# A change to a kernel

A Trainium2 kernel in Tile. Each change is traced through the code before it is run; then its result is given, and at the end why.

## The inputs

From the reference program:

~~~python
kernel_name = 'mk_sandwich_d2_jaxref_r8_7ec8b8'
~~~

The reference program's inputs, by name, type and shape:

~~~text
L0_attn_x: float32 [16, 256, 128]
L0_attn_in_proj_w: float32 [128, 512]
L0_attn_conv_w: float32 [256, 4]
L0_attn_conv_b: float32 [256]
L0_attn_x_proj_w: float32 [256, 40]
L0_attn_dt_proj_w: float32 [8, 256]
L0_attn_dt_proj_b: float32 [256]
L0_attn_A_log: float32 [256, 16]
L0_attn_D_param: float32 [256]
L0_attn_out_proj_w: float32 [256, 128]
L0_ffn_wq: float32 [128, 128]
L0_ffn_bq: float32 [128]
L0_ffn_wk: float32 [128, 128]
L0_ffn_bk: float32 [128]
L0_ffn_wv: float32 [128, 128]
L0_ffn_bv: float32 [128]
L0_ffn_wo: float32 [128, 128]
L0_ffn_bo: float32 [128]
L0_ffn_ln1_g: float32 [128]
L0_ffn_ln1_b: float32 [128]
L0_ffn_ln2_g: float32 [128]
L0_ffn_ln2_b: float32 [128]
L0_ffn_wr: float32 [128, 8]
L0_ffn_w1: float32 [8, 128, 512]
L0_ffn_b1: float32 [8, 512]
L0_ffn_w2: float32 [8, 512, 128]
L0_ffn_b2: float32 [8, 128]
L1_attn_W_qkv: float32 [128, 384]
L1_attn_b_qkv: float32 [384]
L1_attn_W_out: float32 [128, 128]
L1_attn_b_out: float32 [128]
L1_ffn_wqkv: float32 [2, 128, 1536]
L1_ffn_q_scale: float32 [2, 64]
L1_ffn_k_scale: float32 [2, 64]
L1_ffn_wo: float32 [2, 512, 128]
L1_ffn_ln_g: float32 [2, 128]
L1_ffn_ln_b: float32 [2, 128]
L1_ffn_w1: float32 [2, 128, 682]
L1_ffn_b1: float32 [2, 682]
L1_ffn_w2: float32 [2, 341, 128]
L1_ffn_b2: float32 [2, 128]
~~~

## The kernel

This version passes the check below. Parts that the changes do not touch are left out, as marked.

~~~python
from contextlib import ExitStack
import numpy as np
import concourse.bass as bass
import concourse.tile as tile
from concourse import mybir
from concourse._compat import with_exitstack
F32 = mybir.dt.float32
F32R = mybir.dt.float32r
BF16 = mybir.dt.bfloat16
I32 = mybir.dt.int32
AF = mybir.ActivationFunctionType
ALU = mybir.AluOpType
AX = mybir.AxisListType
PSUM = bass.MemoryType.PSUM
EPS = 1e-5
def host_constants():
    c = {}
    p = np.arange(128)
    sel8 = np.zeros((128, 8, 128), np.float32)
    for gi in range(8):
        for col in range(128):
            sel8[:, gi, col] = ((p % 64) // 8 == gi) & ((p % 8) == col // 16)
    c["c_sel8"] = sel8
    selT = np.zeros((128, 4, 32), np.float32)
    for j in range(4):
        selT[p, j, j * 8 + p // 16] = 1.0
    c["c_selT"] = selT
    c["c_ident"] = np.eye(128, dtype=np.float32)
    c["c_iota8"] = np.tile(np.arange(8, dtype=np.float32), (128, 1))
    sc0 = np.ones((128, 16, 5), np.float32)
    sc0[:, :, 0] = 0.0
    c["c_scan0"] = sc0
    c["c_off2"] = np.tile(np.array([[1, -1], [0, 1023]], np.float32), (128, 1, 1))
    sB = np.zeros((128, 2, 128), np.float32)
    for i in range(2):
        for col in range(128):
            sB[8 + 16 * i + col % 16, i, col] = sB[72 + 16 * i + col % 16, i, col] = 1.0
    c["c_selB"] = sB
    c["c_bd4"] = np.where((p[:, None] % 32) // 8 == np.arange(32)[None, :] // 8, 0.0, -1e30).astype(np.float32)
    o2 = np.zeros((128, 32), np.float32)
    o2[0:64, 0] = o2[64:128, 1] = 1.0
    c["c_ones2"] = o2
    c["c_zero"] = np.zeros((128, 256), np.float32)
    c["c_slot"] = (p[:, None] + 128 * np.arange(8)[None, :]).astype(np.float32)
    c["c_tri"] = np.triu(np.ones((128, 128), np.float32), 1)
    c["c_bd"] = (p[:, None] // 8 == np.arange(16)[None, :]).astype(np.float32)
    lm = np.full((128, 384), -1e30, np.float32)
    q, k = np.arange(128)[:, None], np.arange(256)[None, :]
    def ok(qi):
        win = qi // 64
        return (k <= qi) & (qi <= k + 64) & (k // 64 <= win) & (k // 64 >= win - 1)
# ... lines 52 to 54 left out
    c["c_lmask2"] = np.ascontiguousarray(lm2)
    f = np.float32
    half = np.arange(0, 64, 2, dtype=f)
    inv = (f(1.0) / np.power(f(10000.0), half / f(64))).astype(f)
    tt = np.arange(256, dtype=f)
    fr = tt[:, None] * inv[None, :]
    fr = np.concatenate([fr, fr], axis=-1)
    base = (half + f(0.4 * 64)) / f(1.4 * 64)
    sc = np.power(base[None, :], ((tt - f(128)) / f(32))[:, None])
    sc = np.concatenate([sc, sc], axis=-1)
    sg = np.where(np.arange(64) < 32, f(-1), f(1))[None, :]
    cos, sin = np.cos(fr), np.sin(fr) * sg
    rot = np.stack([cos * sc, sin * sc, cos / sc, sin / sc], axis=1).astype(f)
    rt = np.tile(rot.reshape(256, 2, 2, 64).transpose(3, 1, 2, 0), (2, 1, 1, 1))
    c["c_rotT"] = np.ascontiguousarray(rt)
# ... lines 70 to 77 left out
def sandwich_kernel(ctx, tc, t, stages=(1, 2, 3, 4, 5), NU=8):
    nc = tc.nc
    V, A, G, T, S = nc.vector, nc.scalar, nc.gpsimd, nc.tensor, nc.sync
    C = 1024
    per = ctx.enter_context(tc.tile_pool(name="per", bufs=1))
    dram = ctx.enter_context(tc.tile_pool(name="dram", bufs=1, space=bass.MemoryType.DRAM))
    def ldc(pool, name, shape, src, eng=None):
        x = pool.tile(shape, F32, tag=name, name=name)
        (eng or S).dma_start(x, src)
        return x
    def column(pool, name, src):
        return ldc(pool, name, [128, 1], src.rearrange("(p o) -> p o", o=1))
    A.preload_act_table_set("natural_log_exp_and_others")
    X = per.tile([128, 32, 128], F32, tag="X", name="X")
# ... lines 92 to 95 left out
    LG = per.tile([128, 32, 8], F32, tag="LG", name="LG")
    IX = per.tile([128, 32, 2], F32, tag="IX", name="IX")
    LC = per.tile([128, 32, 2], F32, tag="LC", name="LC")
    MX = per.tile([128, 32, 2], F32, tag="MX", name="MX")
    iot = ldc(per, "iot", [128, 8], t["c_iota8"])
    cnt16 = per.tile([128, 16], F32, tag="cnt16", name="cnt16")
    V.memset(cnt16, 0.0)
    x2d = dram.tile([128, 32, 128], F32, tag="x2d", name="x2d")
    bufs = [dram.tile([8 * C, 128], F32, tag=f"buf{j}", name=f"buf{j}") for j in range(2)]
    ybuf = dram.tile([8 * C, 128], F32, tag="ybuf", name="ybuf")
    scat = []
    def rsqrt_eps(pool, var, n, tag, clip=False, shape=None):
        ve = pool.tile([128, n], F32, tag=tag + "ve", name=tag + "ve")
        if clip:
            vv = ve.rearrange("p (a b c d) -> p a b c d", b=shape[1], c=shape[2], d=shape[3]) if shape else ve
            V.tensor_scalar(vv, var, 1e-24, None, ALU.max)
        else:
            V.tensor_scalar(ve, var, EPS, None, ALU.add)
        y = pool.tile([128, n], F32, tag=tag + "y", name=tag + "y")
        A.activation(y, ve, AF.Ln)
        A.activation(y, y, AF.Exp, scale=-0.5)
        q = pool.tile([128, n], F32, tag=tag + "q", name=tag + "q")
        V.tensor_tensor(q, y, y, ALU.mult)
        V.scalar_tensor_tensor(q, q, -0.5, ve, ALU.mult, ALU.mult)
        r = pool.tile([128, n], F32, tag=tag + "r", name=tag + "r")
        V.scalar_tensor_tensor(r, q, 1.5, y, ALU.add, ALU.mult)
        return r
    def row_stats(pool, srcs, tag):
        n = len(srcs)
        st = pool.tile([128, n, 6], F32, tag=tag + "st", name=tag + "st")
        mv = pool.tile([128, n, 2], F32, tag=tag + "mv", name=tag + "mv")
        for i, s in enumerate(srcs):
            V.bn_stats(st[:, i, :], s)
            V.bn_aggr(mv[:, i, :], st[:, i, :])
        return mv
    def scale_shift(pool, mv, r, n, tag):
        s = pool.tile([128, n], F32, tag=tag + "ss", name=tag + "ss")
        V.scalar_tensor_tensor(s, mv[:, :, 0], -1.0, r, ALU.mult, ALU.mult)
        return s
    def ln_coeffs(pool, srcs, tag):
        mv = row_stats(pool, srcs, tag)
        r = rsqrt_eps(pool, mv[:, :, 1], len(srcs), tag)
        return r, scale_shift(pool, mv, r, len(srcs), tag), mv
    def g_affine(out, in_, scale, shift):
        G.tensor_scalar(out, in_, scale, shift, ALU.mult, ALU.add)
    def transposes(dst, srcs):
        for i, s in enumerate(srcs):
            T.transpose(dst[:, 128 * i:128 * i + 128], s, ident)
    def pipeline(parts):
        steps = sorted(((a + (b - a) * i / n, k) for k, (a, b, n, _) in enumerate(parts) for i in range(n)))
        for _, k in steps:
            next(parts[k][3], None)
        for p in parts:
            assert next(p[3], "end") == "end"
    def phase1():
        with ExitStack() as pc:
            w = pc.enter_context(tc.tile_pool(name="mw", bufs=1))
            psg = pc.enter_context(tc.tile_pool(name="psg", bufs=2, space=PSUM))
            psy = pc.enter_context(tc.tile_pool(name="psy", bufs=1, space=PSUM))
            psm = pc.enter_context(tc.tile_pool(name="psm", bufs=1, space=PSUM))
            pss = pc.enter_context(tc.tile_pool(name="pss", bufs=2, space=PSUM))
            psa = pc.enter_context(tc.tile_pool(name="psa", bufs=2, space=PSUM))
            def ld(name, shape, src, eng=None):
                return ldc(w, name, shape, src, eng)
            def wt(name, shape, dt=F32):
                return w.tile(shape, dt, tag=name, name=name)
            setup = tc.tile_pool(name="mset", bufs=1)
# ... lines 163 to 175 left out
            sel8f = ldc(sp, "sel8f", [128, 8, 128], t["c_sel8"], A)
            sel8 = wt("sel8", [128, 8, 128], F32R)
            V.tensor_copy(sel8, sel8f)
            wc = sp.tile([128, 4, 256], F32, tag="wc", name="wc")
            for k in range(4):
                V.tensor_tensor(wc[:, k, :], inw[:, 0:256], cwb[:, :, k], ALU.mult)
            def split(name, shape, src):
                hi, lo = wt(name + "h", shape, F32R), wt(name + "l", shape, F32R)
                A.copy(hi, src)
                V.tensor_tensor(lo, src, hi, ALU.subtract)
                return hi, lo
            wcs = split("wc", [128, 4, 256], wc)
            wzs = split("wz", [128, 256], inw[:, 256:512])
            dtws = split("dtw", [128, 256], dtw)
            selBf = ldc(sp, "selBf", [128, 2, 128], t["c_selB"])
            selB = wt("selB", [128, 2, 128], F32R)
            V.tensor_copy(selB, selBf)
            zf = ldc(sp, "zf", [128, 256], t["c_zero"])
            pjs = []
            for i in range(2):
                d = wt(f"pj{i}", [128, 512], F32R)
                for q in range(2):
                    V.tensor_copy(d[:, 256 * q:256 * q + 256], zf)
                pjs.append(d)
            pa = psm.tile([128, 512], F32, tag="m", name="pa")
            T.transpose(pa[:, 0:32], alog, ident[0:32, 0:32])
            aneg = wt("aneg", [128, 32])
            A.activation(aneg, pa[:, 0:32], AF.Exp)
            V.tensor_scalar(aneg, aneg, -1.0, None, ALU.mult)
            das = []
            for i in range(3):
                d = wt(f"da{i}", [128, 2, 256])
                G.memset(d, 0.0)
                das.append(d)
            xT, xL = (wt(nm, [128, 2, 259], F32R) for nm in ("xT", "xL"))
            for d in (xT, xL):
                V.tensor_copy(d[:, :, 0:3], zf[:, 0:6].rearrange("p (b t) -> p b t", b=2))
            aw = {nm: ld("aw" + nm, [128, 128], t["L0_ffn_w" + nm], A) for nm in "qkvo"}
            l1g, l1b = column(w, "l1g", t["L0_ffn_ln1_g"]), column(w, "l1b", t["L0_ffn_ln1_b"])
            l2g, l2b = column(w, "l2g", t["L0_ffn_ln2_g"]), column(w, "l2b", t["L0_ffn_ln2_b"])
            bcol = {nm: column(w, "ab" + nm, t["L0_ffn_b" + nm]) for nm in "qkv"}
            bo_bc = ld("bo_bc", [128, 128], t["L0_ffn_bo"].partition_broadcast(128))
            wr = ld("wr", [128, 8], t["L0_ffn_wr"])
            SC = 8 ** -0.5
            pb = psm.tile([128, 512], F32, tag="m", name="pb")
            for i, nm in enumerate("qkv"):
                T.matmul(pb[:, i:i + 1], aw[nm], l1b, start=True, stop=True)
            for i, nm in enumerate("qkv"):
                V.tensor_tensor(bcol[nm], bcol[nm], pb[:, i:i + 1], ALU.add)
            V.tensor_scalar(bcol["q"], bcol["q"], SC, None, ALU.mult)
            V.tensor_scalar(aw["q"], aw["q"], l1g, SC, ALU.mult, ALU.mult)
            V.tensor_scalar(aw["k"], aw["k"], l1g, None, ALU.mult)
            V.tensor_scalar(aw["v"], aw["v"], l1g, None, ALU.mult)
            onesf = wt("onesf", [128, 128])
            V.memset(onesf, 1.0)
            bvx, l2x = sp.tile([128, 128], F32, tag="bvx", name="bvx"), sp.tile([128, 128], F32, tag="l2x", name="l2x")
            V.tensor_scalar(bvx, onesf, bcol["v"], None, ALU.mult)
            V.tensor_scalar(l2x, onesf, l2b, None, ALU.mult)
            pb2 = psa.tile([128, 512], F32, tag="a", name="pb2")
            T.matmul(pb2[:, 0:128], bvx, aw["o"], start=True, stop=True)
            T.matmul(pb2[:, 128:136], l2x, wr, start=True, stop=True)
            V.tensor_tensor(bo_bc, bo_bc, pb2[:, 0:128], ALU.add)
            br_bc = wt("br_bc", [128, 8])
            V.tensor_copy(br_bc, pb2[:, 128:136])
            V.tensor_scalar(wr, wr, l2g, None, ALU.mult)
            Q4fs, K4fs = [], []
            for i in range(2):
                for lst, nm, val in ((Q4fs, "Q4f", 0.0), (K4fs, "K4f", 1.0)):
                    d = wt(f"{nm}{i}", [128, 4, 256])
                    G.memset(d, val)
                    lst.append(d)
            VXs = []
            for i in range(3):
                vx = wt(f"VX{i}", [128, 2, 16, 32])
                G.memset(vx, 0.0)
                G.memset(vx[:, :, :, 8:9], 1.0)
                VXs.append(vx)
            tri = ld("tri", [128, 128], t["c_tri"])
            sc0 = ld("sc0", [128, 16, 5], t["c_scan0"])
            off2 = ld("off2", [128, 2, 2], t["c_off2"])
            zt = wt("zt", [128, 1, 128])
            G.memset(zt, 0.0)
            for b in bufs:
                for q in range(8):
                    S.dma_start(b[C * q:C * q + C, :].rearrange("(p i) d -> p i d", p=128), zt.to_broadcast([128, 8, 128]))
            setup.__exit__(None, None, None)
            fk = pc.enter_context(tc.tile_pool(name="fk", bufs=2))
            ak = pc.enter_context(tc.tile_pool(name="ak", bufs=2))
            sm = pc.enter_context(tc.tile_pool(name="sm", bufs=2))
            nda = [0]
            def ft(name, shape=None, dt=F32, bufs=3):
                return fk.tile(shape or [128, 512], dt, tag="ftmp" if dt == F32 else "ftmpr", bufs=bufs, name=name)
            fronts = {}
            def front(u):
# ... lines 270 to 274 left out
                pT = psm.tile([128, 512], F32, tag="m", name="pT")
                transposes(pT, [xn[:, i, :] for i in range(4)])
                pTb = pT.rearrange("p (b t) -> p b t", b=2)
                A.copy(xT[:, :, 3:259], pTb)
                V.tensor_tensor(xL[:, :, 3:259], pTb, xT[:, :, 3:259], ALU.subtract)
                yield
                xz = fk.tile([128, 4, 512], F32, tag="xz", name="xz")
                for c in range(4):
                    px = psm.tile([128, 2, 256], F32, tag="m", name="px")
                    cs = slice(128 * (c % 2), 128 * (c % 2) + 128)
                    taps = [(wcs, k, slice(k, k + 256)) for k in range(4)] if c < 2 else [(wzs, None, slice(3, 259))]
                    mms = []
                    for (wh, wl), k, ts in taps:
                        wh, wl = (x[:, cs] if k is None else x[:, k, cs] for x in (wh, wl))
                        mms += [(wh, xT[:, :, ts]), (wh, xL[:, :, ts]), (wl, xT[:, :, ts])]
                    for n, (a, b) in enumerate(mms):
                        T.matmul(px, a, b, start=(n == 0), stop=(n == len(mms) - 1))
                    if c < 2:
                        A.activation(xz[:, c, :], px.rearrange("p b t -> p (b t)"), AF.Identity, bias=convb[:, c:c + 1])
                    else:
                        A.copy(xz[:, c, :], px.rearrange("p b t -> p (b t)"))
                    yield
                A.activation(xz, xz, AF.Silu)
                tc.keep_in_program_order(A.preload_act_table_set("natural_log_exp_and_others"))
                pd = psm.tile([128, 512], F32, tag="m", name="pd")
# ... lines 300 to 302 left out
                A.copy(pj[0:40], pd[0:40])
                V.tensor_tensor(pj[64:104], pd[0:40], pj[0:40], ALU.subtract)
                yield
                rep = []
                for i, nm in enumerate("BC"):
                    pb = psm.tile([128, 512], F32, tag="m", name="pb" + nm)
                    T.matmul(pb, selB[:, i, :], pj, start=True, stop=True)
                    rp = fk.tile([128, 512], F32, tag="rep" + nm, name="rep" + nm)
                    A.copy(rp, pb)
                    rep.append(rp)
                    yield
                stk = {}
                for dc in range(2):
                    pe = psm.tile([128, 512], F32, tag="m", name="pe")
                    for n, x in enumerate(dtws):
                        T.matmul(pe, x[:, 128 * dc:128 * dc + 128], pj, start=(n == 0), stop=(n == 1))
                    b = dtb[:, dc:dc + 1]
                    e1, dt = ft("e1"), ft("dt")
                    A.activation(e1, pe, AF.Abs, bias=b)
                    A.activation(dt, pe, AF.Relu, bias=b)
                    A.activation(e1, e1, AF.Exp, scale=-1.0)
                    A.activation(e1, e1, AF.Ln, bias=1.0)
                    G.tensor_tensor(dt, dt, e1, ALU.add)
                    du = ft("du")
                    G.tensor_tensor(du, dt, xz[:, dc, :], ALU.mult)
                    for nm, src in (("t", dt), ("u", du)):
                        for h in range(2):
                            k = fk.tile([128, 512], F32R, tag=f"st{nm}{h}", bufs=2, name=f"st{nm}{h}")
                            r0 = slice(64 * h, 64 * h + 64)
                            A.copy(k[64 * h:64 * h + 64], src[r0])
                            if h == 0:
                                V.tensor_tensor(k[64:128], src[r0], k[0:64], ALU.subtract)
                            else:
                                V.tensor_tensor(k[0:64], src[r0], k[64:128], ALU.subtract)
                            stk[nm, dc, h] = k
                        yield
                fronts[u] = xz, rep, stk
            def loop(u):
                xz, rep, stk = fronts.pop(u)
                Xu = X[:, 4 * u:4 * u + 4, :]
                yg = fk.tile([128, 2, 512], F32, tag="yg", bufs=1, name="yg")
                for dc in range(2):
                    py = psy.tile([128, 512], F32, tag="y", name="py")
                    for j in range(4):
                        hcs = []
                        for ct in range(4):
                            gl = ct * 4 + j
                            g, half, gi = dc * 16 + gl, gl // 8, gl % 8
                            p1 = psg.tile([128, 2, 256], F32, tag="g", name="p1")
# ... lines 352 to 355 left out
                            p2 = psg.tile([128, 512], F32, tag="g", name="p2")
                            T.matmul(p2, sel8[:, gi, :], stk["u", dc, half], start=True, stop=True)
                            hh = fk.tile([128, 512], F32, tag="h", bufs=5, name="hh")
                            V.tensor_tensor(hh, p2, rep[0], ALU.mult)
                            V.tensor_tensor_scan(hh, da.rearrange("p b t -> p (b t)"), hh, 0.0, ALU.mult, ALU.add)
                            G.tensor_tensor(hh, hh, rep[1], ALU.mult)
                            hcs.append(hh)
                            yield
                        for ct in range(4):
# ... lines 365 to 367 left out
                po = psy.tile([128, 4, 128], F32, tag="y", name="po")
# ... lines 369 to 372 left out
                lno = fk.tile([128, 4, 128], F32, tag="h", bufs=5, name="lno")
                for i in range(4):
                    V.tensor_scalar(lno[:, i, :], po[:, i, :], mv[:, i, 0:1], r[:, i:i + 1], ALU.subtract, ALU.mult)
                G.tensor_tensor(Xu, Xu, lno, ALU.add)
            def at(name, shape=None, tag=None, dt=F32, bufs=2):
                return ak.tile(shape or [128, 256], dt, tag=tag or name, bufs=bufs, name=name)
            def pa(name, shape):
                return psa.tile(shape, F32, tag="a", name=name)
            heads = {}
            def attn_qkv(b):
                Q4f, K4f = Q4fs[b % 2], K4fs[b % 2]
                Xb = X[:, 2 * b:2 * b + 2, :]
                r, s, mv = ln_coeffs(sm, [Xb[:, i, :] for i in range(2)], "c")
                v2 = sm.tile([128, 2], F32, tag="v2", name="v2")
                V.tensor_tensor(v2, mv[:, :, 1], r, ALU.mult)
                V.tensor_tensor(v2, v2, r, ALU.mult)
                r1 = rsqrt_eps(sm, v2, 2, "d")
                rr = sm.tile([128, 2, 2], F32, tag="rr", name="rr")
                V.tensor_tensor(rr[:, 0, :], r, r1, ALU.mult)
                V.tensor_tensor(rr[:, 1, :], s, r1, ALU.mult)
                rs = sm.tile([128, 2, 2], F32, tag="rs1", bufs=5, name="rs1")
                V.tensor_copy(rs[:, 0, :], r)
                V.tensor_copy(rs[:, 1, :], s)
                hn = at("hn", [128, 2, 128], "atmp")
                for i in range(2):
                    A.activation(hn[:, i, :], Xb[:, i, :], AF.Identity, scale=rr[:, 0, i:i + 1], bias=rr[:, 1, i:i + 1])
                ph = pa("ph", [128, 256])
                transposes(ph, [hn[:, i, :] for i in range(2)])
                hT = at("hT", None, "atmp")
                A.copy(hT, ph)
                yield
                VX = VXs[b % 3]
                pq = pa("pq", [128, 2, 256])
                xq = at("xq", [128, 2, 256], "xq", bufs=1)
                for i, nm in enumerate("qk"):
                    T.matmul(pq[:, i, :], aw[nm], hT, start=True, stop=True)
                for i, nm in enumerate("qk"):
                    A.activation(xq[:, i, :], pq[:, i, :], AF.Identity, bias=bcol[nm])
                yield
                hi = at("hi", [128, 2, 256], "qhi", F32R, 1)
                lo = at("lo", [128, 2, 256], "qlo", F32R, 1)
                V.tensor_copy(hi, xq)
                V.tensor_tensor(lo, xq, hi, ALU.subtract)
                K4 = at("K4", [128, 4, 256], "K4", F32R, 3)
                Q4 = at("Q4", [128, 4, 256], "Q4", F32R)
                for i, (nm, f, d) in enumerate((("q", Q4f, Q4), ("k", K4f, K4))):
                    sd = dram.tile([16, 3, 8, 256], F32, tag="sd" + nm, bufs=2, name="sd" + nm)
                    for j, x in enumerate((hi, lo, hi) if i == 0 else (hi, hi, lo)):
                        S.dma_start(sd[:, j], x[:, i, :].bitcast(F32))
                    for r_ in range(4):
                        S.dma_start(f[32 * r_:32 * r_ + 24], sd.rearrange("(g r) j d t -> r (j d) g t", r=4)[r_])
                    G.tensor_scalar(d, f, 1.0, 0.0, ALU.mult, ALU.add)
                    yield
                pv = pa("pv", [128, 2, 128])
                for i in range(2):
                    T.matmul(pv[:, i, :], hT[:, 128 * i:128 * i + 128], aw["v"], start=True, stop=True)
                A.copy(VX[:, :, :, 0:8], pv.rearrange("p i (h d) -> p i h d", h=16))
                heads[b] = Q4, K4, rs
            def attn_max(b):
                Q4, K4, rs = heads[b]
                Q4f = Q4fs[b % 2]
                nmx = sm.tile([128, 2, 4, 4], F32, tag="nmx", name="nmx")
                for i in range(2):
                    for r_ in range(4):
                        for g in (0, 2):
                            pS = pss.tile([128, 2, 256], F32, tag="s", name="pS")
                            for k in range(2):
                                T.matmul(pS[:, k, :], Q4[32 * r_:32 * r_ + 24, g + k, 128 * i:128 * i + 128], K4[32 * r_:32 * r_ + 24, g + k, :], start=True, stop=True)
                            V.tensor_reduce(nmx[:, i, g:g + 2, r_], pS, AX.X, ALU.max, negate=True)
                            yield
                nm2 = sm.tile([128, 2, 16, 2], F32R, tag="nm2", name="nm2")
                nmf = nmx.rearrange("p i g r -> p i (g r)")
                V.tensor_copy(nm2[:, :, :, 0], nmf)
                V.tensor_tensor(nm2[:, :, :, 1], nmf, nm2[:, :, :, 0], ALU.subtract)
                pm = pa("pm", [32, 256])
                transposes(pm, [nm2[:, i].rearrange("p h j -> p (h j)").bitcast(F32) for i in range(2)])
                mT = at("mT", [32, 256], "atmp")
                A.copy(mT, pm)
                md = dram.tile([16, 2, 256], F32, tag="md", bufs=2, name="md")
                S.dma_start(md.rearrange("h j t -> (h j) t"), mT)
                for r_ in range(4):
                    S.dma_start(Q4f[32 * r_ + 24:32 * r_ + 26], md.rearrange("(g r) j t -> r j g t", r=4)[r_])
                Q4b = at("Q4b", [128, 4, 256], dt=F32R)
                G.tensor_scalar(Q4b, Q4f, 1.0, 0.0, ALU.mult, ALU.add)
                heads[b] = Q4b, K4, rs
            def attn_out(b, H2s):
                ho = 2 * (b % 2)
                if ho == 0:
                    H2s[b // 2] = ak.tile([128, 4, 128], F32, tag="H2", name="H2")
                H2 = H2s[b // 2]
                Q4b, K4, rs = heads.pop(b)
                VX = VXs[b % 3]
                ogs = [at("og", [128, 2, 256]) for _ in range(2)]
                for g in range(4):
                    po = pa("po", [128, 256])
                    es = []
                    for r_ in range(4):
                        pS = pss.tile([128, 2, 256], F32, tag="s", name="pST")
                        for kt in range(2):
                            T.matmul(pS[:, kt, :], K4[32 * r_:32 * r_ + 26, g, 128 * kt:128 * kt + 128], Q4b[32 * r_:32 * r_ + 26, g, :], start=True, stop=True)
                        e = ak.tile([128, 2, 256], F32, tag="E", bufs=5, name="E")
                        A.activation(e, pS, AF.Exp)
                        es.append(e)
                        yield
                    for kt in range(2):
                        for r_ in range(4):
                            T.matmul(po[32 * r_:32 * r_ + 32, :], VX[:, kt, 4 * g + r_, :], es[r_][:, kt, :], start=(kt == 0), stop=(kt == 1))
                    A.copy(ogs[g // 2][:, g % 2, :], po)
                    yield
                o = at("o", [128, 2, 16, 8], "otmp")
                for i in range(2):
                    pt = pa("pt", [128, 16, 32])
                    for g in range(4):
                        T.transpose(pt[:, 4 * g:4 * g + 4, :].rearrange("p r k -> p (r k)"), ogs[g // 2][:, g % 2, 128 * i:128 * i + 128], ident)
                    rc = sm.tile([128, 16], F32, tag="rc", name="rc")
                    V.reciprocal(rc, pt[:, :, 8])
                    V.tensor_tensor(o[:, i], pt[:, :, 0:8], rc[:, :, None].to_broadcast([128, 16, 8]), ALU.mult)
                pt2 = pa("pt2", [128, 256])
                transposes(pt2, [o[:, i].rearrange("p h d -> p (h d)") for i in range(2)])
                oT = at("oT", None, "otmp")
                A.copy(oT, pt2)
                yield
                xnb = at("xnb", [128, 2, 128], bufs=1)
                for i in range(2):
                    g_affine(xnb[:, i, :], X[:, 2 * b + i, :], rs[:, 0, i:i + 1], rs[:, 1, i:i + 1])
                G.tensor_tensor(xnb, xnb, bo_bc[:, None, :].to_broadcast([128, 2, 128]), ALU.add)
                pw = pa("pw", [128, 2, 128])
                for i in range(2):
                    T.matmul(pw[:, i, :], oT[:, 128 * i:128 * i + 128], aw["o"], start=True, stop=True)
                X2 = at("X2", [128, 2, 128], "otmp")
                V.tensor_tensor(X2, pw, xnb, ALU.add)
                S.dma_start(x2d[:, 2 * b:2 * b + 2, :], X2)
                yield
                r, s, _ = ln_coeffs(sm, [X2[:, i, :] for i in range(2)], "e")
                for i in range(2):
                    g_affine(H2[:, ho + i, :], X2[:, i, :], r[:, i:i + 1], s[:, i:i + 1])
                p3 = pa("p3", [128, 256])
                transposes(p3, [H2[:, ho + i, :] for i in range(2)])
                h2T = at("h2T", None, "otmp")
                A.copy(h2T, p3)
                pl = pa("pl", [128, 2, 8])
                for i in range(2):
                    T.matmul(pl[:, i, :], h2T[:, 128 * i:128 * i + 128], wr, start=True, stop=True)
                V.tensor_tensor(LG[:, 2 * b:2 * b + 2, :], pl, br_bc[:, None, :].to_broadcast([128, 2, 8]), ALU.add)
            def route(u, H2s):
                H2 = H2s.pop(u)
                us = slice(4 * u, 4 * u + 4)
                io = iot[:, None, :].to_broadcast([128, 4, 8])
                oh = sm.tile([128, 4, 2, 8], F32, tag="oh", name="oh")
                lg = LG[:, us, :]
                for j in range(2):
                    mx, ix = MX[:, us, j], IX[:, us, j]
                    V.tensor_reduce(mx, lg, AX.X, ALU.max)
                    q = sm.tile([128, 4, 8], F32, tag="rq", name="rq")
                    V.tensor_tensor(q, lg, mx[:, :, None].to_broadcast([128, 4, 8]), ALU.is_equal)
                    V.scalar_tensor_tensor(q, q, -8.0, io, ALU.mult, ALU.add)
                    V.tensor_reduce(ix, q, AX.X, ALU.min)
                    V.tensor_tensor(oh[:, :, j, :], q, ix[:, :, None].to_broadcast([128, 4, 8]), ALU.is_equal)
                    if j == 0:
                        lg = sm.tile([128, 4, 8], F32, tag="lg2", name="lg2")
# ... lines 533 to 536 left out
                pp = psa.tile([128, 2, 4, 16], F32, tag="a", name="pp")
                T.matmul(pp[:, 0].rearrange("p i e -> p (i e)"), tri, ohf, start=True, stop=True)
                T.matmul(pp[:, 1].rearrange("p i e -> p (i e)"), onesf, ohf, start=True, stop=True)
                arr = sm.tile([128, 16, 5], F32, tag="arr", name="arr")
                V.tensor_copy(arr[:, :, 0], cnt16)
                V.tensor_copy(arr[:, :, 1:5], pp[:, 1].rearrange("p i e -> p e i"))
                inc = sm.tile([128, 16, 5], F32, tag="inc", name="inc")
                V.tensor_tensor_scan(inc.rearrange("p e i -> p (e i)"), sc0.rearrange("p e i -> p (e i)"), arr.rearrange("p e i -> p (e i)"), 0.0, ALU.mult, ALU.add)
                V.tensor_copy(cnt16, inc[:, :, 4])
                loc = sm.tile([128, 4, 16], F32, tag="loc", name="loc")
# ... lines 547 to 549 left out
                v = sm.tile([128, 4, 2], F32, tag="rv", name="rv")
                V.tensor_scalar(v, lcs, float(C), -65536.0, ALU.is_lt, ALU.mult)
                sl = sm.tile([128, 4, 2], F32, tag="rs", name="rs")
                V.tensor_tensor(sl, lcs, off2[:, 0:1, :].to_broadcast([128, 4, 2]), ALU.mult)
                V.tensor_tensor(sl, sl, off2[:, 1:2, :].to_broadcast([128, 4, 2]), ALU.add)
                V.scalar_tensor_tensor(sl, ixs, float(C), sl, ALU.mult, ALU.add)
                si = sm.tile([128, 4, 2], I32, tag="si", bufs=3, name="si")
                V.scalar_tensor_tensor(si, v, 65536.0, sl, ALU.add, ALU.add)
                for i in range(4):
                    for j in range(2):
                        ins = G.indirect_dma_start(bufs[j][:], bass.IndirectOffsetOnAxis(ap=si[:, i, j:j + 1], axis=0), H2[:, i, :], None, bounds_check=8 * C - 1, oob_is_err=False)
                        for k in scat:
                            tc.declare_no_dep(ins.ins, k.ins, reason="distinct rows")
                        scat.append(ins)
                yield
            parts, H2 = [], {}
            AT = 3.01
            for u in range(NU):
                if 1 in stages:
                    parts.append((2 * u + -2, 2 * u + 0, 14, front(u)))
                    parts.append((2 * u, 2 * u + 2, 34, loop(u)))
                if 2 in stages:
                    for b in (2 * u, 2 * u + 1):
                        at_ = b + AT
                        parts.append((at_ + -1, at_ + -1 + 1, 5, attn_qkv(b)))
                        parts.append((at_ + 0, at_ + 0 + 1, 18, attn_max(b)))
                        parts.append((at_ + 1.5, at_ + 1.5 + 1.1, 25, attn_out(b, H2)))
                    parts.append((at_ + 1.5 + 1.2, at_ + 1.5 + 1.3, 2, route(u, H2)))
            pipeline(parts)
    def phase2():
        with ExitStack() as pc:
            w = pc.enter_context(tc.tile_pool(name="ew", bufs=1))
            wk = pc.enter_context(tc.tile_pool(name="ek", bufs=2))
            sm = pc.enter_context(tc.tile_pool(name="es", bufs=1))
            psm = pc.enter_context(tc.tile_pool(name="epsm", bufs=4, space=PSUM))
            psh = pc.enter_context(tc.tile_pool(name="epsh", bufs=4, space=PSUM))
            def s3(name, shape=None, dt=F32):
                return sm.tile(shape or [128, 32, 8], dt, tag=name, name=name)
# ... lines 588 to 592 left out
            b1c = w.tile([128, 8, 4], F32, tag="b1c", name="b1c")
            sid = ldc(w, "sid", [128, 8], t["c_slot"])
            pb = psm.tile([128, 512], F32, tag="m", name="pb1")
            T.transpose(pb[:, 0:32], b1r, ident[0:32, 0:32])
            V.tensor_copy(b1c, pb[:, 0:32].rearrange("p (e k) -> p e k", e=8))
            pb2 = psm.tile([128, 512], F32, tag="m", name="pb2")
# ... lines 599 to 602 left out
            w1h = w.tile([128, 8, 512], F32R, tag="w1h", name="w1h")
            w1l = w.tile([128, 8, 512], F32R, tag="w1l", name="w1l")
            for e in range(8):
                V.tensor_scalar(w1h[:, e], w1f[:, e], g2c, None, ALU.mult)
                V.scalar_tensor_tensor(w1l[:, e], w1f[:, e], g2c, w1h[:, e], ALU.mult, ALU.subtract)
            n1 = cnt16[:, 0:8]
            m2 = s3("m2", [128, 8, 8])
            V.tensor_tensor(m2, sid[:, None, :].to_broadcast([128, 8, 8]), n1[:, :, None].to_broadcast([128, 8, 8]), ALU.is_ge)
            ybs = []
            for e in range(8):
                be = []
                for j in range(2):
                    b = wk.tile([128, 8, 128], F32, tag=f"be{j}", name=f"be{j}")
                    d = S.dma_start(b, bufs[j][C * e:C * e + C, :].rearrange("(i p) d -> p i d", p=128))
                    for k in scat:
                        tc.add_manual_dep(d.ins, k.ins.name, mybir.DependencyInfo(mybir.DependencyClass.Sync, mybir.DependencyReason.DATA), reason="rows are in place")
                    be.append(b)
                for i in range(8):
                    V.scalar_tensor_tensor(be[0][:, i, :], be[1][:, i, :], m2[:, e, i:i + 1], be[0][:, i, :], ALU.mult, ALU.add)
                ye = wk.tile([128, 8, 128], F32, tag="ye", name="ye")
                for hf in range(2):
                    pt = psm.tile([128, 512], F32, tag="m", name="pt")
                    transposes(pt, [be[0][:, 4 * hf + i, :] for i in range(4)])
                    xh = wk.tile([128, 512], F32R, tag="xh", name="xh")
                    xl = wk.tile([128, 512], F32R, tag="xl", name="xl")
                    A.copy(xh, pt)
                    V.tensor_tensor(xl, pt, xh, ALU.subtract)
                    hs = []
                    for k in range(4):
                        ph = psh.tile([128, 512], F32, tag="h", name="ph")
                        sl = slice(128 * k, 128 * k + 128)
                        T.matmul(ph, w1h[:, e, sl], xh, start=True, stop=False)
                        T.matmul(ph, w1h[:, e, sl], xl, start=False, stop=False)
                        T.matmul(ph, w1l[:, e, sl], xh, start=False, stop=True)
                        h = wk.tile([128, 512], F32, tag=f"hh{k}", name=f"hh{k}")
                        if k % 2:
                            V.tensor_scalar(h, ph, b1c[:, e, k:k + 1], 0.0, ALU.add, ALU.max)
                        else:
                            A.activation(h, ph, AF.Relu, bias=b1c[:, e, k:k + 1])
                        hs.append(h)
                    py = psm.tile([128, 4, 128], F32, tag="m", name="py")
                    for i in range(4):
                        for k in range(4):
                            T.matmul(py[:, i, :], hs[k][:, 128 * i:128 * i + 128], w2f[:, e, k, :], start=(k == 0), stop=(k == 3))
                    V.tensor_tensor(ye[:, 4 * hf:4 * hf + 4, :], py, b2b[:, e:e + 1, :].to_broadcast([128, 4, 128]), ALU.add)
                S.dma_start(ybuf[C * e:C * e + C, :].rearrange("(i p) d -> p i d", p=128), ye)
            def bc8(x):
                return x[:, :, None].to_broadcast([128, 32, 8])
# ... lines 651 to 682 left out
            for u in range(NU):
                x2 = wk.tile([128, 4, 128], F32, tag="x2", name="x2")
                S.dma_start(x2, x2d[:, 4 * u:4 * u + 4, :])
                for i in range(4):
                    ti = 4 * u + i
                    for j, p in enumerate((p1, p2)):
                        y = wk.tile([128, 128], F32, tag="yy", bufs=8, name="yy")
# ... lines 690 to 696 left out
    def phase3():
        with ExitStack() as pc:
            w = pc.enter_context(tc.tile_pool(name="lw", bufs=1))
            psq = pc.enter_context(tc.tile_pool(name="lpq", bufs=2, space=PSUM))
            pss = pc.enter_context(tc.tile_pool(name="lps", bufs=3, space=PSUM))
            pso = pc.enter_context(tc.tile_pool(name="lpo", bufs=1, space=PSUM))
            psf = pc.enter_context(tc.tile_pool(name="lpf", bufs=2, space=PSUM))
            SC = 8 ** -0.5
            setup = tc.tile_pool(name="lset", bufs=1)
# ... lines 706 to 709 left out
            cwo = w.tile([128, 4, 4, 128], F32, tag="cwo", name="cwo")
# ... lines 711 to 721 left out
            selR = w.tile([16, 4, 128], F32R, tag="selR", name="selR")
            V.tensor_copy(selR, selRf)
            Ysh = []
            for i in range(2):
                d = w.tile([128, 4, 128], F32, tag=f"Ysh{i}", name=f"Ysh{i}")
                V.memset(d, 0.0)
                Ysh.append(d)
            ge = w.tile([128, 3, 512], F32, tag="ge", name="ge")
            V.memset(ge[:, 2, :], 0.0)
            def split(name, shape, src):
                hi = w.tile(shape, F32R, tag=name + "h", name=name + "h")
                lo = w.tile(shape, F32R, tag=name + "l", name=name + "l")
                A.copy(hi, src)
                V.tensor_tensor(lo, src, hi, ALU.subtract)
                return hi, lo
            L = []
            for l in range(2):
# ... lines 739 to 743 left out
                b1 = w.tile([128, 6], F32, tag=f"b1{l}", name=f"b1{l}")
                pb = psf.tile([128, 512], F32, tag="f", name="pb")
# ... lines 746 to 758 left out
                w2 = w.tile([128, 3, 128], F32, tag=f"w2{l}", name=f"w2{l}")
# ... lines 760 to 763 left out
                tabs = w.tile([128, 2, 2, 256], F32, tag=f"tab{l}", name=f"tab{l}")
                qs = sp.tile([128, 2, 2], F32, tag="qs", name="qs")
# ... lines 766 to 776 left out
            wk = pc.enter_context(tc.tile_pool(name="lk", bufs=1))
            sm = pc.enter_context(tc.tile_pool(name="ls", bufs=2))
            def sb(name, shape=None, tag=None, dt=F32, bufs=1):
                return wk.tile(shape or [128, 4, 128], dt, tag=tag or name, bufs=bufs, name=name)
            def st(name, shape, dt=F32):
                return sm.tile(shape, dt, tag=name, name=name)
            def pf(name, shape):
                return psf.tile(shape, F32, tag="f", name=name)
            def pq(name, shape):
                return psq.tile(shape, F32, tag="q", name=name)
            def norm4(dst, src, tag):
                r, s, _ = ln_coeffs(sm, [src[:, i, :] for i in range(4)], tag)
                for i in range(4):
                    g_affine(dst[:, i, :], src[:, i, :], r[:, i:i + 1], s[:, i:i + 1])
            Ys, QK, OT = {}, {}, {}
            def attn1(u):
# ... lines 793 to 857 left out
                yd = dram.tile([512, 128], F32, tag="yd", bufs=2, name="yd")
# ... lines 859 to 864 left out
            def begin(u):
                Y = Ys[u] = sb("Y", bufs=4)
                norm4(Y, X[:, 4 * u:4 * u + 4, :], "i")
                yield
            def finish(u):
                Y, Xu = Ys.pop(u), X[:, 4 * u:4 * u + 4, :]
                norm4(Y, Y, "j")
                G.tensor_tensor(Xu, Xu, Y, ALU.add)
                yield
            def shifted(ysh, Y):
                S.dma_start(ysh[:, :, 0:64], Y[:, :, 0:64])
                S.dma_start(ysh[1:128, :, 64:128], Y[0:127, :, 64:128])
                S.dma_start(ysh[0:1, 1::2, 64:128], Y[127:128, 0::2, 64:128])
            def hilo(src, n, pool, tag):
                pt = pool("pth", [128, 128 * n])
                transposes(pt, [src[:, i, :] for i in range(n)])
                hi, lo = (sb(x, [128, 128 * n], x + tag, F32R) for x in ("hi", "lo"))
                A.copy(hi, pt)
                V.tensor_tensor(lo, pt, hi, ALU.subtract)
                return hi, lo
            def mm3(out, lh, rh):
                T.matmul(out, lh[0], rh[0], start=True, stop=False)
                T.matmul(out, lh[0], rh[1], start=False, stop=False)
                T.matmul(out, lh[1], rh[0], start=False, stop=True)
# ... lines 889 to 896 left out
                def get(c):
                    pR = pf("pR", [128, 2, 256])
                    for k in range(2):
                        T.matmul(pR[:, k, :], selR[:, 2 * c + k, :], rT, start=True, stop=True)
                    return pR
                return get
            def qkv(b, l):
# ... lines 904 to 907 left out
                rq = sm.tile([128, 2, 8], F32, tag="rq", bufs=3, name="rq")
# ... lines 909 to 957 left out
            def inner(b, l):
# ... lines 959 to 963 left out
                for n in range(5):
                    if n < 4:
                        pp = [pss.tile([128, 2, 128], F32, tag="s", name="ps") for _ in range(2)]
# ... lines 967 to 973 left out
                        E = got[n] = sb("E", [128, 2, 2, 128], bufs=3)
# ... lines 975 to 978 left out
                    if n > 0:
                        c = n - 1
                        E = got.pop(c)
                        pt = pss.tile([128, 2, 2, 128], F32, tag="s", name="pte")
# ... lines 983 to 985 left out
                        if c % 2 == 0:
                            po = pso.tile([128, 2, 256], F32, tag="o", name="po")
# ... lines 988 to 1065 left out
_INS = [
# ... lines 1067 to 1074 left out
def kernel(**inputs):
    import concourse.bacc as bacc
    from concourse.bass_utils import run_bass_kernel_spmd
    nc = bacc.Bacc("TRN2", target_bir_lowering=False, num_devices=1)
    arrays = {n: np.ascontiguousarray(inputs[n]) for n in _INS}
    arrays.update(host_constants())
    aps = {n: nc.dram_tensor(n, a.shape, mybir.dt.from_np(a.dtype), kind="ExternalInput").ap() for n, a in arrays.items()}
    aps["out"] = nc.dram_tensor("out", (16, 256, 128), F32, kind="ExternalOutput").ap()
    with tile.TileContext(nc, schedule_with_timeline_sim=True) as tc:
        sandwich_kernel(tc, aps)
    r = run_bass_kernel_spmd(nc, [arrays], core_ids=[0])
    return r.results[0]["out"]
~~~

## The check

Each version is built for the chip and then run in the instruction-level simulator with its race detector on. The run must end, and the outputs must be finite and agree with the reference within bounds. A version can fail by a data race, a semaphore race, a deadlock, NaN or inf, wrong values, a read of memory that it has not written, or a refusal by the build. The simulator fills memory that was never written with NaN and refuses most reads of bytes that still belong to an earlier tile. Tile gives a tile its slot at its first write; tiles of one tag take their slots in the order in which the code first writes them, while other ready work may be reordered; a deadlock over slots is found when the kernel is built.

## Change 1, to the kernel above

~~~diff
--- before.py
+++ after.py
@@ -40,6 +40,7 @@
     o2 = np.zeros((128, 32), np.float32)
     o2[0:64, 0] = o2[64:128, 1] = 1.0
     c["c_ones2"] = o2
+    c["c_e2"] = (np.arange(32)[:, None] // 2 == np.arange(16)[None, :]).astype(np.float32)
     c["c_zero"] = np.zeros((128, 256), np.float32)
     c["c_slot"] = (p[:, None] + 128 * np.arange(8)[None, :]).astype(np.float32)
     c["c_tri"] = np.triu(np.ones((128, 128), np.float32), 1)
@@ -238,12 +239,13 @@
             br_bc = wt("br_bc", [128, 8])
             V.tensor_copy(br_bc, pb2[:, 128:136])
             V.tensor_scalar(wr, wr, l2g, None, ALU.mult)
-            Q4fs, K4fs = [], []
-            for i in range(2):
-                for lst, nm, val in ((Q4fs, "Q4f", 0.0), (K4fs, "K4f", 1.0)):
-                    d = wt(f"{nm}{i}", [128, 4, 256])
-                    G.memset(d, val)
-                    lst.append(d)
+            Kzs, sdq = [], []
+            for i in range(3):
+                d = wt(f"Kz{i}", [128, 4, 2, 256])
+                G.memset(d, 0.0)
+                for r_ in range(4):
+                    G.memset(d[32 * r_:32 * r_ + 32, :, r_ % 2, :], 1.0)
+                Kzs.append(d)
             VXs = []
             for i in range(3):
                 vx = wt(f"VX{i}", [128, 2, 16, 32])
@@ -255,6 +257,10 @@
             off2 = ld("off2", [128, 2, 2], t["c_off2"])
             zt = wt("zt", [128, 1, 128])
             G.memset(zt, 0.0)
+            for i in range(2):
+                d = dram.tile([16, 32, 256], F32, tag=f"sdq{i}", name=f"sdq{i}")
+                S.dma_start(d[:, 24:32, :].rearrange("h p (a c) -> h (p a) c", a=2), zt[0:16].to_broadcast([16, 16, 128]))
+                sdq.append(d)
             for b in bufs:
                 for q in range(8):
                     S.dma_start(b[C * q:C * q + C, :].rearrange("(p i) d -> p i d", p=128), zt.to_broadcast([128, 8, 128]))
@@ -380,7 +386,7 @@
                 return psa.tile(shape, F32, tag="a", name=name)
             heads = {}
             def attn_qkv(b):
-                Q4f, K4f = Q4fs[b % 2], K4fs[b % 2]
+                Kz, sd = Kzs[b % 3], sdq[b % 2]
                 Xb = X[:, 2 * b:2 * b + 2, :]
                 r, s, mv = ln_coeffs(sm, [Xb[:, i, :] for i in range(2)], "c")
                 v2 = sm.tile([128, 2], F32, tag="v2", name="v2")
@@ -403,41 +409,42 @@
                 yield
                 VX = VXs[b % 3]
                 pq = pa("pq", [128, 2, 256])
-                xq = at("xq", [128, 2, 256], "xq", bufs=1)
+                hi = at("hi", [128, 2, 256], "qhi", F32R, 1)
+                lo = at("lo", [128, 2, 256], "qlo", F32R, 1)
                 for i, nm in enumerate("qk"):
                     T.matmul(pq[:, i, :], aw[nm], hT, start=True, stop=True)
                 for i, nm in enumerate("qk"):
-                    A.activation(xq[:, i, :], pq[:, i, :], AF.Identity, bias=bcol[nm])
-                yield
-                hi = at("hi", [128, 2, 256], "qhi", F32R, 1)
-                lo = at("lo", [128, 2, 256], "qlo", F32R, 1)
-                V.tensor_copy(hi, xq)
-                V.tensor_tensor(lo, xq, hi, ALU.subtract)
-                K4 = at("K4", [128, 4, 256], "K4", F32R, 3)
-                Q4 = at("Q4", [128, 4, 256], "Q4", F32R)
-                for i, (nm, f, d) in enumerate((("q", Q4f, Q4), ("k", K4f, K4))):
-                    sd = dram.tile([16, 3, 8, 256], F32, tag="sd" + nm, bufs=2, name="sd" + nm)
-                    for j, x in enumerate((hi, lo, hi) if i == 0 else (hi, hi, lo)):
-                        S.dma_start(sd[:, j], x[:, i, :].bitcast(F32))
-                    for r_ in range(4):
-                        S.dma_start(f[32 * r_:32 * r_ + 24], sd.rearrange("(g r) j d t -> r (j d) g t", r=4)[r_])
-                    G.tensor_scalar(d, f, 1.0, 0.0, ALU.mult, ALU.add)
-                    yield
+                    A.activation(hi[:, i, :], pq[:, i, :], AF.Identity, bias=bcol[nm])
+                for i, nm in enumerate("qk"):
+                    V.scalar_tensor_tensor(lo[:, i, :], pq[:, i, :], bcol[nm], hi[:, i, :], ALU.add, ALU.subtract)
+                yield
+                for j, x in enumerate((hi, lo, hi)):
+                    S.dma_start(sd[:, 8 * j:8 * j + 8], x[:, 0, :].bitcast(F32))
+                Q4 = at("Q4", [128, 4, 256], "Q4", F32, 3)
+                S.dma_start(Q4, sd.rearrange("(g r) p t -> (r p) g t", r=4))
+                yield
+                sk = dram.tile([16, 3, 8, 256], F32, tag="sdk", bufs=2, name="sdk")
+                for j, x in enumerate((hi, hi, lo)):
+                    S.dma_start(sk[:, j], x[:, 1, :].bitcast(F32))
+                for r_ in range(4):
+                    S.dma_start(Kz[32 * r_:32 * r_ + 24, :, r_ % 2, :], sk.rearrange("(g r) j d t -> r (j d) g t", r=4)[r_])
+                yield
                 pv = pa("pv", [128, 2, 128])
                 for i in range(2):
                     T.matmul(pv[:, i, :], hT[:, 128 * i:128 * i + 128], aw["v"], start=True, stop=True)
                 A.copy(VX[:, :, :, 0:8], pv.rearrange("p i (h d) -> p i h d", h=16))
-                heads[b] = Q4, K4, rs
+                heads[b] = Q4, Kz.bitcast(F32R), rs
             def attn_max(b):
-                Q4, K4, rs = heads[b]
-                Q4f = Q4fs[b % 2]
+                Q4, Kz, rs = heads[b]
+                Q4r = Q4.bitcast(F32R)
                 nmx = sm.tile([128, 2, 4, 4], F32, tag="nmx", name="nmx")
                 for i in range(2):
-                    for r_ in range(4):
+                    for r_ in (0, 2, 1, 3):
+                        rows = slice(64 * (r_ // 2), 64 * (r_ // 2) + 64)
                         for g in (0, 2):
                             pS = pss.tile([128, 2, 256], F32, tag="s", name="pS")
                             for k in range(2):
-                                T.matmul(pS[:, k, :], Q4[32 * r_:32 * r_ + 24, g + k, 128 * i:128 * i + 128], K4[32 * r_:32 * r_ + 24, g + k, :], start=True, stop=True)
+                                T.matmul(pS[:, k, :], Q4r[rows, g + k, 128 * i:128 * i + 128], Kz[rows, g + k, r_ % 2, :], start=True, stop=True)
                             V.tensor_reduce(nmx[:, i, g:g + 2, r_], pS, AX.X, ALU.max, negate=True)
                             yield
                 nm2 = sm.tile([128, 2, 16, 2], F32R, tag="nm2", name="nm2")
@@ -451,25 +458,24 @@
                 md = dram.tile([16, 2, 256], F32, tag="md", bufs=2, name="md")
                 S.dma_start(md.rearrange("h j t -> (h j) t"), mT)
                 for r_ in range(4):
-                    S.dma_start(Q4f[32 * r_ + 24:32 * r_ + 26], md.rearrange("(g r) j t -> r j g t", r=4)[r_])
-                Q4b = at("Q4b", [128, 4, 256], dt=F32R)
-                G.tensor_scalar(Q4b, Q4f, 1.0, 0.0, ALU.mult, ALU.add)
-                heads[b] = Q4b, K4, rs
+                    S.dma_start(Q4[32 * r_ + 24:32 * r_ + 26], md.rearrange("(g r) j t -> r j g t", r=4)[r_])
             def attn_out(b, H2s):
                 ho = 2 * (b % 2)
                 if ho == 0:
                     H2s[b // 2] = ak.tile([128, 4, 128], F32, tag="H2", name="H2")
                 H2 = H2s[b // 2]
-                Q4b, K4, rs = heads.pop(b)
+                Q4, Kz, rs = heads.pop(b)
+                Q4r = Q4.bitcast(F32R)
                 VX = VXs[b % 3]
                 ogs = [at("og", [128, 2, 256]) for _ in range(2)]
                 for g in range(4):
                     po = pa("po", [128, 256])
                     es = []
                     for r_ in range(4):
+                        rows = slice(64 * (r_ // 2), 64 * (r_ // 2) + 64)
                         pS = pss.tile([128, 2, 256], F32, tag="s", name="pST")
                         for kt in range(2):
-                            T.matmul(pS[:, kt, :], K4[32 * r_:32 * r_ + 26, g, 128 * kt:128 * kt + 128], Q4b[32 * r_:32 * r_ + 26, g, :], start=True, stop=True)
+                            T.matmul(pS[:, kt, :], Kz[rows, g, r_ % 2, 128 * kt:128 * kt + 128], Q4r[rows, g, :], start=True, stop=True)
                         e = ak.tile([128, 2, 256], F32, tag="E", bufs=5, name="E")
                         A.activation(e, pS, AF.Exp)
                         es.append(e)
~~~

### Trace

1. The hunks, in the diff's order.
 - `c_e2` [32,16] is added to the host constants.
 - Q4f/K4f (four [128,4,256] tiles) give way to `Kz0..2`, [128,4,2,256] F32, memset by GpSimd, plus the list `sdq`.
 - `sdq0/1` are new DRAM tiles [16,32,256]; rows 24:32 are zeroed from `zt`.
 - `attn_qkv`: tile xq goes. `hi` and `lo` are written straight from PSUM `pq`. Q goes through `sdq[b%2]` into tag Q4 (F32, bufs 3). K goes through tag sdk into `Kz`.
 - `attn_max`: operands are 64-row slices, the r_ order is (0,2,1,3), and the reads are F32R bitcasts. Q4b goes; the maxima go by DMA into Q4 rows 32r+24 and 32r+25.
 - `attn_out`: the same 64-row slices of Kz and Q4.

2. `c_e2`: `arrays.update(host_constants())` declares it as an input, and no printed line reads it. An unread input moves no bytes of the kernel.

3. Kz contents. For r_=0..3 the memset of 1.0 hits rows 32r_..32r_+31 in half r_%2, after the whole tile got 0.0. The K DMA then overwrites the first 24 of those rows, in the same half.
 - Half 0, rows 0:64: rows 0..23 K of r=0, 24..31 ones, 32..63 zero.
 - Half 1, rows 0:64: rows 0..31 zero, 32..55 K of r=1, 56..63 ones.
 - Rows 64:128 repeat this for r=2 and r=3.
 Every byte is written before any read, and the zeros and ones are never overwritten later. Memset and overlapping memset share tile d on GpSimd with equal partitions per core; Tile records the write-after-write.

4. Q4 contents. `sd.rearrange("(g r) p t -> (r p) g t", r=4)`: the r step is 32*256 = 8192 elements and the p step 256 with count 32, so (r p) merges into one dim of 128. Partition 32r+p, group g holds head 4g+r, the mapping that the per-r DMA had. Do rows 24..31 hold anything unwritten? `sdq` rows 0:24 come from the three j writes (0:8, 8:16, 16:24). Rows 24:32 come from `zt`: [16,8,256] viewed as [16,16,128], the source `zt[0:16].to_broadcast([16,16,128])`, and `G.memset(zt, 0.0)` stands before it. All 128 partitions of Q4 are therefore defined by one DMA.

5. Arithmetic of a score. For r_=1, rows 0:64, half 1: rows 0..31 contribute Q(r=0)*0 = 0, rows 32..55 the three products hi*hi, lo*hi, hi*lo, and rows 56..63 zero*1 in `attn_max`. After the md DMA, rows 56 and 57 carry the negated maximum in two parts, so `attn_out` adds it with the ones; rows 58..63 stay zero. The other head's maximum, in rows 24 and 25, meets half 1's zeros. Finite times zero is zero. The new r_ order changes only when `nmx[:, i, g:g+2, r_]` is filled, not where.

6. hi/lo. `hi` is Identity(pq + b) in F32R; `lo` = (pq + b) - hi on VectorE, one PSUM input plus an SBUF tensor and a [128,1] pointer. The Trainium skill allows a single PSUM tensor input, so this is legal. ScalarE on pq half 1 and VectorE on half 0 share a bank; two engines at once there would be a collision, but Tile serializes same-bank accesses within a tensor, and V also waits on hi. A slight rounding difference between the two sums would land in lo, so precision stays.

7. The slots of Q4, three. Can the write of Q4(b+3) be traced before the last read of Q4(b)? `attn_qkv(b+3)` starts at b+5.01 and takes five steps of 0.2. Step 0 ends at hT, step 1 at lo, and step 2 writes Q4: b+5.41. `attn_out(b)` starts at b+4.51 with steps of 0.044. Group g takes five steps, so its last Q4 read (g=3, r_=3) is step 18: b+5.302. The release comes first in code order. The md write into Q4(b) is the last step of `attn_max`, index 16 of 18: b+3.01+0.889 = b+3.90, after its own matmuls and before `attn_out` at b+4.51. For b=0, 1, 2 the slots are fresh; b=3 reuses slot 0, and b=15 needs that of b=12, by the same offsets.

8. Kz[b%3] is one persistent tile per index. `attn_qkv(b+3)` rewrites it in step 3, at b+5.61, after b+5.302, so no batch reads a later batch's K; the DMA waits on the tensor reads that Tile tracked. `sdq[b%2]`: the rewrite by b+2 is traced two units after the Q4 load of b, a tracked write-after-read. The tags qhi/qlo have one slot: both are last read by the sk DMAs in step 3 of b, and written next in step 1 of b+1, which is b+3.21 against b+2.61. The order is consistent, with no cycle.

9. Generator counts: `attn_qkv` has yields after hT, lo, Q4 and Kz, four, with the end in the fifth call; 5 is declared. `attn_max` yields 2*4*2 = 16 and ends in call 17 of 18. `attn_out` is unchanged at 25. The pipeline assertion holds.

10. PE placement. The slices start at partition 0 or 64 with 64 rows, so two row tiles. The Trainium skill warns that different row tiles must not write one PSUM bank together. Both matmuls of a pS use the same rows, and the next user of that bank, possibly rows 64:128, gets the slot only after the reduce or Exp has read it. Closed by the pool tag "s" with two slots. Each k output is 256 columns, and its start=True clears bits only; no sum is left open.

11. F32R operands. The old code made Q4 and K4 as F32R by a GpSimd copy; now DMA-filled and memset F32 tiles are bitcast. Are the values already rounded? hi, lo and nm2 were written as F32R, and DMAs of F32 bitcasts keep the bits; mT passes a PE transpose and a ScalarE copy in fp32; 0 and 1 are exact. Whether the builder demands a rounding producer for such a matmul, the Trainium skill does not say; values give no cause for a difference, but this remains the open risk. Old rows went through the same DRAM bounce.

12. Space per partition in phase 1: Kz +24 KiB, Q4f/K4f -16, xq -2, K4 -12, Q4b -8, Q4 +4: net -10 KiB once fk, ak and sm are open. During setup the pool w is 8 KiB larger, while those three pools do not yet exist. Deciding lines in front, route and loop are left out; they use none of the renamed tiles in what is printed.

13. Weighing: no fault was found in layout, initialisation, slot order, banks or counts. The riskiest access is the 64-row matmul on bitcast Kz/Q4, whose unused rows must be zero; `G.memset(d, 0.0)` and the `sdq` zero rows close it. A refusal over the F32R bitcast is the remaining doubt. The forecast is a pass.

Verdict before the run: it passes the check (chance of passing: 75 in 100).

### Result

The version passed the check.

## Why change 1 passed

A near version deadlocked:

~~~text
DeadlockException: Deadlock detected!
Tile xnb_3007 (needed by I-3008, InstTensorScalarPtr from kernel.py::141) is waiting for a slot of tag 'xnb' (without tag= or offset=, a tile's tag is its name) of pool 'ak' (bufs=1); all of that tag's slots are held by xnb_2412.
Tile Q4_1863 (needed by I-1864, InstDMACopy from kernel.py::424) is waiting for a slot of tag 'Q4' (without tag= or offset=, a tile's tag is its name) of pool 'ak' (bufs=2); all of that tag's slots are held by Q4_1109, Q4_1434.
[cut]
~~~

From that version to this one (the hunks that bear on the fault; 3 others are left out):

~~~diff
--- before.py
+++ after.py
@@ -241,9 +241,9 @@
             V.tensor_scalar(wr, wr, l2g, None, ALU.mult)
             Kzs, sdq = [], []
-            for i in range(2):
-                d = wt(f"Kz{i}", [128, 4, 4, 256])
+            for i in range(3):
+                d = wt(f"Kz{i}", [128, 4, 2, 256])
                 G.memset(d, 0.0)
                 for r_ in range(4):
-                    G.memset(d[32 * r_:32 * r_ + 32, :, r_, :], 1.0)
+                    G.memset(d[32 * r_:32 * r_ + 32, :, r_ % 2, :], 1.0)
                 Kzs.append(d)
             VXs = []
@@ -387,5 +387,5 @@
             heads = {}
             def attn_qkv(b):
-                Kz, sd = Kzs[b % 2], sdq[b % 2]
+                Kz, sd = Kzs[b % 3], sdq[b % 2]
                 Xb = X[:, 2 * b:2 * b + 2, :]
                 r, s, mv = ln_coeffs(sm, [Xb[:, i, :] for i in range(2)], "c")
@@ -421,5 +421,5 @@
                 for j, x in enumerate((hi, lo, hi)):
                     S.dma_start(sd[:, 8 * j:8 * j + 8], x[:, 0, :].bitcast(F32))
-                Q4 = at("Q4", [128, 4, 256], "Q4", F32, 2)
+                Q4 = at("Q4", [128, 4, 256], "Q4", F32, 3)
                 S.dma_start(Q4, sd.rearrange("(g r) p t -> (r p) g t", r=4))
                 yield
~~~

The place where this could most easily have broken is Q4's slot order, held by `Q4 = at("Q4", [128, 4, 256], "Q4", F32, 3)`.

Q4(b) is last read in `attn_out(b)` at b+5.302. With three slots, Q4(b+3) is first written at b+5.41, after that read.

The near version had two slots, so Q4(b+2), written at b+4.41, waited for Q4(b). The message shows this: `Q4_1863` waits on `Q4_1109` and `Q4_1434`, likely b=2 waiting on b=0 and b=1.

The printed code likely closes the cycle through tag "s". `attn_max(b+2)` starts at b+5.01, so its first pS precedes in code order the `attn_out(b)` pST tiles from b+5.038 to b+5.302. That pS needs Q4(b+2), while Q4(b) needs those later pST tiles. The deciding rule, that tiles of one tag are first written in code order, is the stated behaviour of Tile.

The `xnb` line fits an unfinished `attn_out(0)` and is likely a symptom.

`Kzs[b % 3]` removes another fault. With `b % 2`, the K write at b+4.61 precedes reads from b+4.642 on, so they would take the wrong batch's K (not run).

On a chip. No chip run of this version is shown, and a pass in the simulator leaves that open.

The trace in hindsight. Step 7 decided it: first write at b+5.41 against last read at b+5.302, both of which recount. It did not follow tag "s", through which a shortage likely becomes a cycle. Step 8 rightly closed Kz.

Step 3 is false in "on GpSimd with equal partitions per core". The memsets of `d[32 * r_:32 * r_ + 32, ...]` count cores from their own start, so at r_=1 core 0 writes partitions 32 to 47, which core 2 wrote in the full memset. What remains is the ordering that Tile records for the overlap.

The pass settles step 11's doubt: the build accepts the F32R bitcasts. Step 12's net of -10 KiB recounts. No step rests on left-out lines.

To carry over. When a change lengthens a tile's life into a later pipeline stage, compare its last read with the first write that reuses its slot. Then check whether the stages between share another tag whose code order closes a cycle.
